# A change to a kernel

A Trainium2 kernel in Tile. Each change is traced through the code before it is run; then its result is given, and at the end why.

## The inputs

From the reference program:

~~~python
kernel_name = 'mk_seq_preln_d2_jaxref_r4_9938b0'
~~~

The reference program's inputs, by name, type and shape:

~~~text
L0_attn_x: float32 [4, 1024, 256]
L0_attn_W_qkv: float32 [256, 768]
L0_attn_W_out: float32 [256, 256]
L0_ffn_gate_w: float32 [256, 8]
L0_ffn_gate_b: float32 [8]
L0_ffn_rw1: float32 [8, 256, 512]
L0_ffn_rb1: float32 [8, 512]
L0_ffn_rw2: float32 [8, 256, 512]
L0_ffn_rb2: float32 [8, 512]
L0_ffn_rw3: float32 [8, 512, 256]
L0_ffn_rb3: float32 [8, 256]
L0_ffn_sw1: float32 [2, 256, 512]
L0_ffn_sb1: float32 [2, 512]
L0_ffn_sw2: float32 [2, 256, 512]
L0_ffn_sb2: float32 [2, 512]
L0_ffn_sw3: float32 [2, 512, 256]
L0_ffn_sb3: float32 [2, 256]
L1_attn_wq: float32 [256, 256]
L1_attn_bq: float32 [256]
L1_attn_wk: float32 [256, 256]
L1_attn_bk: float32 [256]
L1_attn_wv: float32 [256, 256]
L1_attn_bv: float32 [256]
L1_attn_wo: float32 [256, 256]
L1_attn_bo: float32 [256]
L1_attn_gamma: float32 [256]
L1_attn_beta: float32 [256]
L1_ffn_gate_w: float32 [256, 8]
L1_ffn_experts: float32 [8, 256, 256]
~~~

## The kernel

This version passes the check below. Parts that the changes do not touch are left out, as marked.

~~~python
from contextlib import ExitStack
import concourse.bass as bass
import concourse.tile as tile
from concourse import mybir
from concourse._compat import with_exitstack
from concourse.masks import make_identity
F32 = mybir.dt.float32
F32R = mybir.dt.float32r
BF16 = mybir.dt.bfloat16
I32 = mybir.dt.int32
U32 = mybir.dt.uint32
AF = mybir.ActivationFunctionType
ALU = mybir.AluOpType
AX = mybir.AxisListType
PSUM = bass.MemoryType.PSUM
P = 128
D = 256
NB = 4
S = 1024
# ... lines 20 to 24 left out
DH = 16
WIN = 64
E = 8
FF = 512
NF = FF // P
CAP = S // E
EPS = 1e-5
CLIP = 1e-6
NEG = -1e30
@with_exitstack
def two_layers(
# ... lines 36 to 57 left out
    bk: bass.AP,
# ... lines 59 to 67 left out
):
    nc = tc.nc
    mm = nc.tensor.matmul
    const = ctx.enter_context(tc.tile_pool(name="const", bufs=1))
    small = ctx.enter_context(tc.tile_pool(name="small", bufs=3))
# ... lines 73 to 75 left out
    def two_banks():
        return psa.tile([P, 1024], F32, tag="two", name="two")
# ... lines 78 to 81 left out
    def one_bank():
        turns.append(0)
        return acc_bank() if len(turns) % 2 else misc_bank()
    turns = []
    x_rows = x_in.rearrange("b s d -> (b s) d")
    out_rows = out.rearrange("b s d -> (b s) d")
# ... lines 88 to 92 left out
    ident = const.tile([P, P], F32, tag="ident", name="ident")
    make_identity(nc, ident)
    identb = const.tile([P, P], BF16, tag="identb", name="identb")
    make_identity(nc, identb)
# ... lines 97 to 100 left out
    nc.gpsimd.affine_select(
        out=dsel,
        in_=dsel,
        compare_op=ALU.not_equal,
        fill=1.0,
        base=-DH,
        pattern=[[-32, 4], [0, 32]],
        channel_multiplier=1,
    )
    minus_row = const.tile([P, 1], F32, tag="minus_row", name="minus_row")
    nc.vector.tensor_reduce(minus_row, dsel, AX.X, ALU.max, negate=True)
# ... lines 112 to 124 left out
    def normalise_steps(
        u: int, xnT, base: int, each=None, into=None, bank=one_bank
    ):
        for j in range(UT):
# ... lines 129 to 133 left out
            if each is not None:
                each(i, xn)
            tp = bank()
            for kc in range(2):
                nc.tensor.transpose(tp[:, kc * P : (kc + 1) * P], xn[:, kc * P : (kc + 1) * P], ident)
            nc.scalar.copy(
                xnT[:, :, (i - base) * P : (i - base + 1) * P],
# ... lines 141 to 143 left out
    with ExitStack() as lc:
        wpool = lc.enter_context(tc.tile_pool(name="a0_w", bufs=1))
        pool = lc.enter_context(tc.tile_pool(name="a0", bufs=2))
        ST = S // P
        WK = WIN + P
# ... lines 149 to 153 left out
        with tc.tile_pool(name="a0_raw", bufs=1) as rpool:
            for n in range(2):
# ... lines 156 to 159 left out
                )
                w_t = wpool.tile([P, 2, D], F32, name=f"wqk_t{n}")
                for kc in range(2):
                    for j in range(2):
                        half = slice(j * P, (j + 1) * P)
                        (nc.vector if j else nc.gpsimd).tensor_copy(
                            w_t[:, kc, half].rearrange("p (r g d) -> p g r d", r=4, d=DH),
                            w_raw[:, kc, half].rearrange("p (g r d) -> p g r d", r=4, d=DH),
                        )
# ... lines 169 to 184 stand in the diff
        nc.gpsimd.affine_select(
            out=spread.rearrange("p (r c) -> p r c", r=4)[:, :, :DH],
            in_=spread.rearrange("p (r c) -> p r c", r=4)[:, :, :DH],
            compare_op=ALU.not_equal, fill=1.0,
            base=0, pattern=[[-32, 4], [-1, DH]], channel_multiplier=1,
        )
        nc.vector.tensor_reduce(low_rows, spread, AX.X, ALU.max)
        q_buf, k_buf = [], []
        for n in range(2):
            q = wpool.tile([P, 4, S], F32, name=f"qT{n}")
            nc.gpsimd.memset(q[:, 1::2], 0.0)
            q_buf.append(q)
# ... lines 197 to 199 left out
            k_buf.append(k)
        vals = {}
        def project(u: int):
            b, uu = divmod(u, S // UN)
            ahead = list(range((u + 1) * UT, (u + 4) * UT)) if u in (1, 4) else []
            xnT = pool.tile([P, 2, UN], F32, tag="xnT", name="xnT_a0")
            yield from normalise_steps(u, xnT, u * UT, bank=misc_bank)
            cols = slice(uu * UN, (uu + 1) * UN)
            q, k = q_buf[b % 2], k_buf[b % 2]
            for n in range(2):
                for j in range(2):
                    ps = two_banks()[:, :UN]
                    for kc in range(2):
                        mm(
# ... lines 214 to 219 left out
                    if n:
# ... lines 221 to 224 left out
                        nc.scalar.copy(high, ps)
                    else:
                        high = q[:, 2 * j, cols]
                        nc.scalar.activation(high, ps, AF.Copy, scale=DH**-0.5)
                    for r in range(4):
                        nc.sync.dma_start(
                            out=(k if n else q)[32 * r : 32 * r + DH, 2 * j + 1, cols],
                            in_=high[32 * r + DH : 32 * r + 32],
# ... lines 233 to 237 left out
            for jp in range(UT // 2):
                ps = two_banks()
                for jj in range(2):
                    j = 2 * jp + jj
                    for kc in range(2):
                        mm(
# ... lines 244 to 249 left out
                for jj in range(2):
                    v = pool.tile([P, H, 32], F32, tag="v0", name="v0", bufs=11)
                    nc.gpsimd.memset(v[:, :, DH:], 1.0)
                    nc.vector.tensor_copy(
                        v[:, :, :DH],
                        ps[:, jj * 512 : jj * 512 + D].rearrange("p (h d) -> p h d", d=DH),
                    )
                    vals[u * UT + 2 * jp + jj] = v
                for t in ahead[:2]:
                    note(t)
                del ahead[:2]
                yield
            if u in (1, 4):
# ... lines 263 to 308 stand in the diff
            nc.tensor.transpose(ps[:H, :P], tops.pop(i).rearrange("p r g -> p (r g)"), ident)
            topT = small.tile([H, P], F32, tag="topT", name="topT")
            nc.vector.tensor_copy(topT, ps[:H, :P])
            for r in range(4):
                nc.sync.dma_start(
                    out=q_buf[b % 2][32 * r + DH : 32 * r + DH + 1, :, t * P : (t + 1) * P],
                    in_=topT[4 * r : 4 * r + 4, :],
                )
# ... lines 317 to 323 stand in the diff
            heads = pt.rearrange("p r g c -> p (r g) c")
            nc.gpsimd.affine_select(
                out=heads[:, :, :P], in_=heads[:, :, :P], compare_op=ALU.is_ge, fill=0.0,
                base=0, pattern=[[0, 8], [1, P]], channel_multiplier=-1,
            )
            nc.gpsimd.affine_select(
                out=heads[:, :, WIN:n], in_=heads[:, :, WIN:n], compare_op=ALU.is_ge, fill=0.0,
                base=-1, pattern=[[0, 8], [-1, n - WIN]], channel_multiplier=1,
            )
            return pt
        def sums(i: int, gp: int, pt, before, oT_ps):
            for gg in range(2):
                g = 2 * gp + gg
                for r in range(4):
                    mm(
                        oT_ps[32 * r : 32 * r + 32, g * P : (g + 1) * P],
                        lhsT=vals[i][:, 4 * g + r, :],
                        rhs=pt[:, r, gg, :P],
                        start=True,
                        stop=(before is None),
                        skip_group_check=True,
                    )
                if before is None:
                    continue
                for r in range(4):
                    mm(
                        oT_ps[32 * r : 32 * r + 32, g * P : g * P + WIN],
                        lhsT=vals[i - 1][:, 4 * g + r, :],
                        rhs=before[:, r, gg, P:],
                        start=False,
                        stop=True,
                        skip_group_check=True,
                    )
        def put_out(i: int, oT):
            ps = misc_bank()
            for g in range(4):
                nc.tensor.transpose(ps[:, g * P : (g + 1) * P], oT[:, g * P : (g + 1) * P], ident)
            by_head = ps.rearrange("p (h c) -> p h c", h=H)
            rec = small.tile([P, H, 1], F32, tag="rec0", name="rec0")
            nc.vector.reciprocal(rec[:, :, 0], by_head[:, :, DH])
            c = pool.tile([P, D], F32, tag="ctx", name="ctx0")
            nc.vector.tensor_tensor(
                c.rearrange("p (h d) -> p h d", h=H),
                by_head[:, :, :DH],
                rec.to_broadcast([P, H, DH]),
# ... lines 369 to 372 left out
            for kc in range(2):
                nc.tensor.transpose(ps[:, kc * P : (kc + 1) * P], c[:, kc * P : (kc + 1) * P], ident)
            cT = pool.tile([P, 2, P], F32, tag="cT", name="cT0")
            nc.scalar.copy(cT.rearrange("p k t -> p (k t)"), ps[:, :D])
            yield
            y_ps = misc_bank()
            for kc in range(2):
                mm(y_ps[:, :D], lhsT=cT[:, kc, :], rhs=wo_t[:, kc, :], start=(kc == 0), stop=(kc == 1))
# ... lines 381 to 384 left out
        def some(n: int):
            for _ in range(n):
                jobs = outs or between
                if jobs and next(jobs[0], jobs) is jobs:
# ... lines 389 to 398 left out
        for i in range(AHEAD):
            for gp in range(2):
                maxima(i, gp)
# ... lines 402 to 404 left out
        for i in range(NT + 1):
            if i % UT == 1:
# ... lines 407 to 409 left out
                between.clear()
# ... lines 411 to 415 left out
            for gp in range(2):
                if i < NT:
                    pts[i, gp] = weigh(i, gp)
                if i:
                    sums(
                        last, gp, pts[last, gp],
                        pts.get((last - 1, gp)) if last % ST else None, oT_ps,
                    )
                some(1)
                if m < NT:
                    maxima(m, gp)
                some(2 - gp)
# ... lines 428 to 430 left out
            if i:
                oT = work.tile([P, 512], F32, tag="oT", name="oT0", bufs=2)
                nc.scalar.copy(oT, oT_ps)
# ... lines 434 to 437 left out
    def paced(ins, other):
        tc.add_manual_dep(
            ins,
# ... lines 441 to 446 left out
    fdram = fc.enter_context(tc.tile_pool(name="f1_d", bufs=1, space=bass.MemoryType.DRAM))
    GB = 2
    GE = GB * E
    TB = S // P
    GT = GB * TB
# ... lines 452 to 454 left out
    nc.gpsimd.iota(expert_no_i, pattern=[[1, E]], base=0, channel_multiplier=0)
# ... lines 456 to 458 left out
    nc.vector.tensor_scalar(first_slot, expert_no, float(CAP), -1.0, ALU.mult, ALU.add)
    place1_i = fpool.tile([P, 1], I32, name="place1_i")
    nc.gpsimd.iota(place1_i, pattern=[[0, 1]], base=1, channel_multiplier=1)
# ... lines 462 to 465 left out
    y_d = [fdram.tile([E * CAP + 1, D], F32, name=f"y_d{b}") for b in range(NB)]
    rank_d = [fdram.tile([S * E, 1], F32, name=f"rank_d{b}") for b in range(GB)]
    none = fpool.tile([P, S * E // P], F32, name="none")
    nc.gpsimd.memset(none, 0.0)
    for b in range(GB):
        nc.gpsimd.dma_start(out=rank_d[b].rearrange("(p n) o -> p (n o)", p=P), in_=none)
    for b in range(NB):
        nc.gpsimd.dma_start(
            out=y_d[b][E * CAP :, :].rearrange("o (p n) -> (o p) n", p=4), in_=none[:4, :]
# ... lines 475 to 478 left out
    with ExitStack() as lc:
        wpool = ffn0.enter_context(tc.tile_pool(name="f0_w", bufs=1))
        spool = ffn0.enter_context(tc.tile_pool(name="f0_s", bufs=2))
# ... lines 482 to 515 left out
        nc.gpsimd.iota(down_i, pattern=[[-1, E]], base=E, channel_multiplier=0)
# ... lines 517 to 520 left out
        nc.gpsimd.affine_select(
            out=before_m, in_=before_m, compare_op=ALU.is_ge, fill=0.0,
            base=-1, pattern=[[1, P]], channel_multiplier=-1,
# ... lines 524 to 527 left out
        nc.gpsimd.iota(full_i, pattern=[[P, NT]], base=0, channel_multiplier=0)
# ... lines 529 to 655 left out
        first = load_expert(spool, sw1[0], sw2[0], sw3[0])
# ... lines 657 to 686 left out
        ps = one_bank()
        pos_ps = ps[:, : (NT + 1) * E].rearrange("p (i e) -> p i e", e=E)
        mm(
            pos_ps[:, :NT, :], lhsT=before_m, rhs=marks, start=True, stop=False,
            skip_group_check=True,
        )
        for i in range(NT):
            mm(
# ... lines 695 to 699 left out
                skip_group_check=True,
# ... lines 701 to 711 left out
        tiles = wpool.tile([P, 2, E], F32, name="tiles")
# ... lines 713 to 809 left out
        for t0, nt, n in order:
            cols = nt * P
            rows = slice(t0 * P, t0 * P + cols)
# ... lines 813 to 891 left out
    def gate_steps(i0: int, i1: int, bank, lag: int):
# ... lines 893 to 898 left out
        for t in range(i0, i1):
# ... lines 900 to 907 left out
            nc.gpsimd.dma_start(out=xn_d[t // TB][(t % TB) * P : (t % TB + 1) * P, :], in_=xn)
# ... lines 909 to 912 left out
        for j in range(0, i1 - i0, 2):
            pair = xns[j : j + 2]
            ps = bank()
            for h, xn in enumerate(pair):
                for kc in range(2):
                    c = (2 * h + kc) * P
                    nc.tensor.transpose(ps[:, c : c + P], xn[:, kc * P : (kc + 1) * P], ident)
            xT = gpool.tile([P, 4, P], F32, tag="xTg", name="xTg")
            n = 2 * len(pair)
            nc.scalar.copy(xT[:, :n, :].rearrange("p k t -> p (k t)"), ps[:, : n * P])
# ... lines 923 to 925 left out
        ps = bank()
        for j, xT in enumerate(xTs):
            for kc in range(2):
                mm(
# ... lines 930 to 943 left out
    def share_steps(g: int, bank, lag: int):
        mine = gates[:, g * GT : (g + 1) * GT, :]
        by_seq = mine.rearrange("p (b t) e -> p b t e", b=GB)
        for _ in range(8):
            part = small.tile([P, GB, E], F32, tag="part", name="part")
            nc.vector.tensor_reduce(part, by_seq.rearrange("p b t e -> p b e t"), AX.X, ALU.add)
            for _ in range(lag):
                yield 0
            ps = bank()
            mm(
                ps[:, :GE], lhsT=ones1, rhs=part.rearrange("p b e -> p (b e)"),
                start=True, stop=True,
            )
            rc = small.tile([P, GB, 1, E], F32, tag="rc", name="rc")
            nc.vector.reciprocal(rc[:, :, 0, :], ps[:, :GE].rearrange("p (b e) -> p b e", b=GB))
            nc.vector.tensor_tensor(by_seq, by_seq, rc.to_broadcast([P, GB, TB, E]), ALU.mult)
            rsum = small.tile([P, GT, 1], F32, tag="rsum", name="rsum")
            nc.vector.tensor_reduce(rsum[:, :, 0], mine, AX.X, ALU.add)
            nc.vector.reciprocal(rsum, rsum)
            nc.vector.tensor_tensor(mine, mine, rsum.to_broadcast([P, GT, E]), ALU.mult)
            yield 1
    last_xn = []
    def choose_steps(g: int, bank, chosen, after, parts: int = 1):
        by_tile = gpool.tile([P, TB, 2, GE], F32, tag="by_tile", name="by_tile", bufs=1)
        for n in range(2):
            nc.vector.tensor_copy(
                by_tile[:, :, n].rearrange("p t (b e) -> p t b e", b=GB),
                gates[:, g * GT : (g + 1) * GT, :].rearrange("p (b t) e -> p t b e", b=GB),
            )
        yield 0
        cur = gpool.tile([P, 4, S], F32, tag="cur", name="cur", bufs=1)
        for hf in range(2):
            ps = bank()
            for t in range(TB // 2):
                nc.tensor.transpose(
                    ps[:32, t * P : (t + 1) * P],
                    by_tile[:, hf * TB // 2 + t].rearrange("p n e -> p (n e)"),
                    ident,
                )
            nc.vector.tensor_copy(cur[:32, 0, hf * 512 : (hf + 1) * 512], ps[:32, :])
            yield 1
        top_v = gpool.tile([P, 4, 8], F32, tag="top_v", name="top_v", bufs=1)
        top_i = gpool.tile([P, 4, 8], U32, tag="top_i", name="top_i", bufs=1)
        top_f = gpool.tile([P, 4, 8], F32, tag="top_f", name="top_f", bufs=1)
        rounds = CAP // 8
        def of_round(k: int):
            return slice(32 * (k // 4), 32 * (k // 4) + 32), k % 4
        last = []
        def behind(do, *args, **kw):
            with ExitStack() as order:
                for ins in last:
                    order.enter_context(tc.issue_after(ins))
                last[:] = [do(*args, **kw).ins]
        for k in range(rounds):
# ... lines 998 to 1008 left out
            if (k + 1) % (rounds // parts):
                continue
            part = (k + 1) * parts // rounds - 1
            rows = slice(part * P // parts, (part + 1) * P // parts)
            for a in range(4):
                behind(
                    nc.vector.max_index,
                    out=top_i[rows, a, :], in_max=top_v[rows, a, :], in_values=cur[rows, a, :],
                )
                yield 0
            behind(nc.vector.tensor_copy, top_f[rows], top_i[rows])
            ps = bank()
            n = GE // parts
            for k0, top in enumerate((top_v, top_f)):
                for j in range(part * 4 // parts, (part + 1) * 4 // parts):
                    q = slice(32 * j, 32 * j + 32)
                    for h in range(parts):
                        row = 64 * h + 32 * (j % 2) if parts == 2 else 32 * j
                        with ExitStack() as order:
                            if part:
                                order.enter_context(tc.issue_after(newest["ranks"]))
                            mm(
                                ps[row : row + 32, k0 * n : (k0 + 1) * n],
                                lhsT=top[q].rearrange("p a i -> p (a i)"),
                                rhs=ident[q, 32 * j + h : 32 * j + GE : parts],
# ... lines 1034 to 1036 left out
            slot_gate = gpool.tile([P, n], F32, tag=f"slot_gate{part}", name="slot_gate", bufs=1)
            slot_tok = gpool.tile([P, n], F32, tag=f"slot_tok{part}", name="slot_tok", bufs=1)
            slot_row = gpool.tile([P, n], I32, tag=f"slot_row{part}", name="slot_row", bufs=1)
            nc.vector.tensor_copy(slot_tok, ps[:, n : 2 * n])
            nc.vector.tensor_copy(slot_row, slot_tok)
            nc.scalar.copy(slot_gate, ps[:, :n])
            chosen[g, part] = slot_gate, slot_tok, slot_row
            after()
            yield 1
    def take_rows(slots, columns, pool):
# ... lines 1047 to 1056 left out
        newest["rows"] = ga.ins
        return xgs
    def turned(xgs, pool):
        ps = one_bank()
        for h, xg in enumerate(xgs):
            for kc in range(2):
                c = (2 * h + kc) * P
                nc.tensor.transpose(ps[:, c : c + P], xg[:, kc * P : (kc + 1) * P], ident)
        xgT = pool.tile([P, 4, P], F32, tag="xgT", name="xgT", bufs=3)
        nc.scalar.copy(xgT.rearrange("p k t -> p (k t)"), ps)
        return xgT
    def experts_on(g: int, xgs, pool, w_all):
        slot_gate = chosen[g, 0][0]
        def product(m: int, xgT):
            ps = two_banks()
            for h in range(2):
                for kc in range(2):
                    mm(
                        ps[:, h * D : (h + 1) * D],
                        lhsT=xgT[:, 2 * h + kc, :],
                        rhs=w_all[:, (2 * m + h) % E, kc, :],
                        start=(kc == 0),
                        stop=(kc == 1),
                    )
            for h in range(2):
                b, e = divmod(2 * m + h, E)
                yg = pool.tile([P, D], F32, tag="yg", name="yg", bufs=4)
                nc.scalar.activation(
# ... lines 1085 to 1091 stand in the diff
                xgT = turned(xgs[2 * m : 2 * m + 2], pool)
            if m:
                product(m - 1, last)
            last = xgT
    def half_experts(g: int, part: int, m: int, xgs, pool, w_all):
        slot_gate = chosen[g, part][0]
        with ExitStack() as order:
            if part:
                order.enter_context(tc.issue_after(newest["ranks"]))
            xgT = turned(xgs, pool)
        ps = two_banks()
        for c in range(2):
            for kc in range(2):
                for h in range(2):
                    half = slice(64 * h, 64 * h + 64)
                    mm(
                        ps[half, c * D : (c + 1) * D],
                        lhsT=xgT[:, 2 * c + kc, half],
                        rhs=w_all[:, (2 * (m + c) + h) % E, kc, :],
                        start=(kc == 0),
                        stop=(kc == 1),
                    )
        for c in range(2):
            b = (m + c) // (E // 2)
            yg = pool.tile([P, D], F32, tag="yg", name="yg", bufs=4)
            nc.scalar.activation(
                yg, ps[:, c * D : (c + 1) * D], AF.Copy, scale=slot_gate[:, m + c : m + c + 1]
# ... lines 1119 to 1127 stand in the diff
        key = t3("key")
        nc.vector.tensor_scalar(key, rank, float(E), None, ALU.mult)
        nc.vector.tensor_tensor(key, key, expert_no.to_broadcast([P, n, E]), ALU.add)
        best = t3("best", 1)
        nc.vector.tensor_reduce(best[:, :, 0], key, AX.X, ALU.max)
        nc.vector.tensor_tensor(key, key, best.to_broadcast([P, n, E]), ALU.is_equal)
        nc.vector.tensor_tensor(rank, rank, first_slot.to_broadcast([P, n, E]), ALU.add)
        nc.vector.tensor_tensor(key, key, rank, ALU.mult)
        taken = t3("taken", 1)[:, :, 0]
        nc.vector.tensor_scalar(taken, best[:, :, 0], E - 0.5, None, ALU.is_gt)
        src_f = t3("src_f", 1)[:, :, 0]
        nc.vector.tensor_reduce(src_f, key, AX.X, ALU.add)
        nc.vector.scalar_tensor_tensor(
            src_f, src_f, -float(E * CAP), taken, ALU.add, ALU.mult
        )
        nc.vector.tensor_scalar(src_f, src_f, float(E * CAP), None, ALU.add)
# ... lines 1144 to 1152 stand in the diff
            in_=y_d[b][:, :],
# ... lines 1154 to 1160 stand in the diff
            nc.sync.dma_start(
                out=rank[:, b * TB : (b + 1) * TB, :],
                in_=rank_d[b].rearrange("(t p e) o -> p t (e o)", p=P, e=E),
            )
        return rank
    chosen = {}
    with ExitStack() as lc:
        wpool = lc.enter_context(tc.tile_pool(name="a1_w", bufs=1, side="right"))
        apool = lc.enter_context(tc.tile_pool(name="a1_e", bufs=2, side="right"))
# ... lines 1170 to 1178 left out
        for n, w in enumerate((wq, wk)):
# ... lines 1180 to 1182 left out
            nc.vector.tensor_scalar(
                w_t.rearrange("p k (d c) -> p k d c", c=H),
                w_raw.rearrange("p k (c d) -> p k d c", d=DH),
                1.0 if n else DH**-0.5, None, ALU.mult,
# ... lines 1187 to 1189 left out
        for n, b in enumerate((bq, bk)):
# ... lines 1191 to 1194 left out
        ps = one_bank()
        nc.tensor.transpose(ps[:, :4], b_raw, ident[:4, :4])
        b_col = wpool.tile([P, 4], F32, name="b1_col")
        nc.vector.tensor_copy(b_col, ps[:, :4])
        nc.vector.tensor_scalar(b_col[:, :2], b_col[:, :2], DH**-0.5, None, ALU.mult)
        bv_b = wpool.tile([P, 1, 8, DH], F32, name="bv_b")
        for c2 in range(2):
            nc.sync.dma_start(
                out=bv_b[64 * c2 : 64 * c2 + 64, 0],
                in_=bv.rearrange("(k c d) -> c k d", c=2, d=DH)[c2].partition_broadcast(64),
            )
        HR = 4 * DH
        q_ring, k_ring, top_ring = [], [], []
        def rings(wpool, pairs: int, tops: int):
# ... lines 1209 to 1212 left out
            for _ in range(tops):
# ... lines 1214 to 1217 left out
        minus = wpool.tile([P, P], F32R, name="minus")
        nc.vector.memset(minus.bitcast(F32), 0.0)
        for hh in range(2):
            nc.vector.memset(minus[HR * hh : HR * hh + 2].bitcast(F32), -1.0)
        halves, vals, normed = {}, {}, {}
        newest = {}
        def project(u: int):
            xnT = normed[u] = apool.tile([P, 2, UN], F32, tag="xnT", name="xnT_a1", bufs=1)
            for jp in range(UT // 2):
# ... lines 1227 to 1236 left out
                for kc in range(2):
                    for j, xn in enumerate(xns):
                        c = (2 * kc + j) * P
                        nc.tensor.transpose(ps[:, c : c + P], xn[:, kc * P : (kc + 1) * P], ident)
                nc.scalar.copy(
# ... lines 1242 to 1245 left out
            for n, w_t in enumerate(wqk_t):
                ps = two_banks()
                for g in range(2):
                    for kc in range(2):
                        mm(
# ... lines 1251 to 1265 left out
                d = dram.tile([HU, 2, DH, H, HN], F32, tag=f"halves{n}", name=f"halves{n}")
# ... lines 1267 to 1274 left out
        def values(u: int):
            xnT = normed.pop(u)
            v_t = pool.tile([P, HU, 8, 32], F32, tag="v_t", name="v_t")
            nc.gpsimd.memset(v_t.rearrange("p h k c -> p (h k) c")[:, :, DH:], 1.0)
            for hq in range(HU // 4):
                ps = misc_bank()
                for hh in range(4):
                    t0 = (4 * hq + hh) * HN
                    for kc in range(2):
                        for c2 in range(2):
                            mm(
                                ps[64 * c2 : 64 * c2 + 64, hh * P : (hh + 1) * P],
                                lhsT=xnT[:, kc, t0 : t0 + HN],
                                rhs=wv_t[:, kc].rearrange("p (k c d) -> p c k d", c=2, d=DH)[:, c2],
# ... lines 1289 to 1291 left out
                nc.vector.tensor_tensor(
                    v_t[:, 4 * hq : 4 * hq + 4, :, :DH],
                    ps.rearrange("p (h k d) -> p h k d", k=8, d=DH),
                    bv_b.to_broadcast([P, 4, 8, DH]),
# ... lines 1296 to 1299 left out
        def load(p: int):
            u, i = divmod(p, UT)
            q_st, k_st = q_ring[p % RING].bitcast(F32), k_ring[p % RING].bitcast(F32)
            for hh in range(2):
# ... lines 1304 to 1306 left out
                for m in range(2):
                    row = HR * hh + 2 * DH * m
                    nc.sync.dma_start(out=q_st[row : row + 2 * DH], in_=q_d)
                    for row in (row, row + DH):
                        nc.sync.dma_start(
                            out=k_st[row : row + DH], in_=k_d[DH * m : DH * m + DH]
                        )
        def maxima(p: int, j: int, kk: int, tops):
            q_st, k_st = q_ring[p % RING], k_ring[p % RING]
            sc = two_banks().rearrange("p (h c) -> p h c", h=2)
            for hh in range(2):
                rows = slice(HR * hh, HR * hh + HR)
                mm(
                    sc[:, hh],
                    lhsT=q_st[rows, j * P : (j + 1) * P],
                    rhs=k_st[rows, kk * 512 : (kk + 1) * 512],
# ... lines 1323 to 1325 left out
            newest["vector"] = nc.vector.tensor_reduce(tops[:, :, j, kk], sc, AX.X, ALU.max).ins
        def max_rows(p: int, tops):
            top = small.tile([P, 2 * 8], F32, tag="top", name="top")
            nc.vector.tensor_reduce(
                top, tops.rearrange("p h j k -> p (h j) k"), AX.X, ALU.max
            )
            ps = misc_bank()
            nc.tensor.transpose(ps[:16, :P], top, ident)
            split = small.tile([16, 2, P], F32R, tag="top_split", name="top_split")
            nc.scalar.copy(split[:, 0, :], ps[:16, :P])
# ... lines 1336 to 1348 left out
        def scores(p: int, k: int, rp: int):
# ... lines 1350 to 1352 left out
            for top in range(2):
                for hh in range(2):
                    rows = slice(HR * hh, HR * hh + HR)
# ... lines 1356 to 1365 left out
        def sums(p: int, k: int, hh: int, pts, oT_ps):
            n = 2 * p + hh
            for r in range(4):
                newest["tensor"] = mm(
# ... lines 1370 to 1374 left out
                    skip_group_check=True,
# ... lines 1376 to 1460 left out
            at = gpool.tile([P, GB, E], F32, tag="at", name="at", bufs=1)
# ... lines 1462 to 1501 left out
        def maxima_step(m: int, kk: int):
# ... lines 1503 to 1505 left out
            if j == 0 and kk == 0:
                top_parts[p] = small.tile([P, 2, KT, 2], F32, tag="tops", name="tops")
# ... lines 1508 to 1510 left out
        pools = {"yr": f0pool}
        landing, whole = [], []
        def fetch(i: int, k: int, behind=None):
            yr = pools["yr"].tile([P, D], F32, tag="yr0", name="yr0", bufs=6)
            ga = nc.gpsimd.indirect_dma_start(
                out=yr[:, :],
# ... lines 1517 to 1520 left out
            if behind is not None:
                paced(ga.ins, behind)
            landing.append((i, k, yr))
        def take(lag: int):
            while len(landing) > lag:
                i, k, yr = landing.pop(0)
                nc.vector.scalar_tensor_tensor(
                    x_t[i], yr, weight[k][:, i, :], x_t[i], ALU.mult, ALU.add
# ... lines 1529 to 1535 left out
        def fetches():
            note_some()
            yield 0
            for i, k in to_fetch:
                fetch(i, k, newest["scalar"])
# ... lines 1541 to 1583 left out
        gpool = fc.enter_context(tc.tile_pool(name="f1", bufs=2))
# ... lines 1585 to 1590 left out
        for n, a in enumerate((gamma, beta, bo)):
# ... lines 1592 to 1600 left out
        pools["yr"] = pool
        aside.append(fetches())
        before, oT_ps = None, None
        for s in range(NP * KT + 1):
            p, k = divmod(s, KT)
# ... lines 1606 to 1618 left out
            for half in range(2):
# ... lines 1620 to 1622 left out
                if s:
                    sums(*divmod(s - 1, KT), half, before, oT_ps)
                some(half == 0 and k % 4 == 0)
            before = pts
            if k == 0 and s:
                oT = work.tile([P, 4, 2, HN], F32, tag="oT", name="oT1", bufs=2)
                nc.scalar.copy(
# ... lines 1630 to 1637 left out
    with ExitStack() as lc:
        wpool = lc.enter_context(tc.tile_pool(name="f2_w", bufs=1))
# ... lines 1640 to 1643 left out
        paced(
            nc.gpsimd.iota(place_i, pattern=[[1, S]], base=0, channel_multiplier=0).ins, last_xn[0]
# ... lines 1646 to 1650 left out
        for h in range(2):
            slot_i = wpool.tile([P, 2, E // 2], I32, name=f"slot_i{h}")
            nc.gpsimd.iota(
                slot_i, pattern=[[64, 2], [0, E // 2]], base=1 - 64 * h, channel_multiplier=1
            )
            half = slice(64 * h, 64 * h + 64)
            for part in range(2):
                nc.gpsimd.tensor_scalar(
                    slot_col.rearrange("p n m e -> p n (m e)")[half, part, h :: E + 2],
                    slot_i[half, part, :], 0.5 + 0.5 * part, None, ALU.mult,
                )
        RB = 32 * (GB - 1) + E
        sums_to = wpool.tile([RB, 1 + S], F32, name="sums_to")
        nc.gpsimd.memset(sums_to, 0.0)
        nc.gpsimd.memset(sums_to[:, 0:1], -0.5 * (64 * 65 // 2))
        minus = wpool.tile([RB, RB], F32, name="minus")
        nc.gpsimd.tensor_scalar(minus, ident[:RB, :RB], -1.0, None, ALU.mult)
# ... lines 1668 to 1670 left out
        columns = [(n // E, n) for n in range(GE)]
        xgs0 = take_rows(chosen[0, 0], columns, pool)
        run(share_steps(1, one_bank, 0))
        ready = []
        choose = choose_steps(1, one_bank, chosen, lambda: ready.append(0), 2)
        for _ in range(4):
            next(choose)
        experts_on(0, xgs0, pool, w_all)
        for _ in range(8):
            next(choose)
        src_row = sources(read_ranks(), GT)
        rest = iter([(b, t) for b in range(GB) for t in range(TB)])
        def some_back(n: int):
# ... lines 1684 to 1690 stand in the diff
            tok = chosen[1, part][1][:, m : m + 1]
            hot = pool.tile([P, S], BF16, tag="hot", name="hot", bufs=3)
            if part:
                nc.vector.tensor_scalar(hot, place, tok, None, ALU.is_equal)
            else:
                nc.scalar.activation(hot, place, AF.Sign, bias=half_less[:, m : m + 1])
            b, mb = divmod(m, E // 2)
            for hf in range(2):
                newest["ranks"] = mm(
# ... lines 1700 to 1706 stand in the diff
        while not ready:
            next(choose)
        half_less = wpool.tile([P, E], F32, name="half_less")
        nc.vector.tensor_scalar(half_less, chosen[1, 0][1], -1.0, 0.5, ALU.mult, ALU.add)
        xgs = take_rows(chosen[1, 0], columns, pool)
        for m in range(0, E, 2):
            half_experts(1, 0, m, xgs[m : m + 2], pool, w_all)
            for c in range(2):
                ranks_of(0, m + c)
# ... lines 1716 to 1730 stand in the diff
        some_back(2)
        src_rows = []
        for b in range(GB):
            for m in range(b * E // 2, (b + 1) * E // 2, 2):
                for c in range(2):
                    ranks_of(1, m + c)
                half_experts(1, 1, m, xgs[m : m + 2], pool, w_all)
            mine = slice(32 * b, 32 * b + E)
            rankT = pool.tile([P, S], F32, tag="rankT", name="rankT")
            nc.scalar.copy(rankT[mine], rank_ps[mine, :])
            ps = one_bank()
            for t in range(TB):
                nc.tensor.transpose(
                    ps[:, t * E : (t + 1) * E], rankT[mine, t * P : (t + 1) * P],
# ... lines 1745 to 1756 stand in the diff
    "L0_ffn_rw1", "L0_ffn_rb1", "L0_ffn_rw2", "L0_ffn_rb2", "L0_ffn_rw3", "L0_ffn_rb3",
    "L0_ffn_sw1", "L0_ffn_sb1", "L0_ffn_sw2", "L0_ffn_sb2", "L0_ffn_sw3", "L0_ffn_sb3",
    "L1_attn_wq", "L1_attn_bq", "L1_attn_wk", "L1_attn_bk", "L1_attn_wv", "L1_attn_bv",
    "L1_attn_wo", "L1_attn_bo", "L1_attn_gamma", "L1_attn_beta",
    "L1_ffn_gate_w", "L1_ffn_experts",
]
_OUTS = [((NB, S, D), "float32")]
def kernel(**inputs):
    import numpy as _np
# ... lines 1766 to 1775 left out
    for i, (shape, dtype) in enumerate(_OUTS):
# ... lines 1777 to 1783 left out
~~~

## The check

Each version is built for the chip and then run in the instruction-level simulator with its race detector on. The run must end, and the outputs must be finite and agree with the reference within bounds. A version can fail by a data race, a semaphore race, a deadlock, NaN or inf, wrong values, a read of memory that it has not written, or a refusal by the build. The simulator fills memory that was never written with NaN and refuses most reads of bytes that still belong to an earlier tile. Tile gives a tile its slot at its first write; tiles of one tag take their slots in the order in which the code first writes them, while other ready work may be reordered; a deadlock over slots is found when the kernel is built.

## Change 1, to the kernel above

~~~diff
--- before.py
+++ after.py
@@ -169,16 +169,16 @@
                 wqk_t.append(w_t)
         wo_t = wpool.tile([P, 2, D], F32, name="wo0_t")
         nc.scalar.dma_start(out=wo_t, in_=w_out.rearrange("(k p) e -> p k e", p=P))
-        mask_q = wpool.tile([P, 2, WK], BF16, name="mask_q")
+        mask_q = wpool.tile([P, 2, P], BF16, name="mask_q")
         nc.gpsimd.memset(mask_q, 0.0)
-        nc.gpsimd.affine_select(
-            out=mask_q, in_=mask_q, compare_op=ALU.is_ge, fill=NEG,
-            base=-1, pattern=[[0, 2], [1, WK]], channel_multiplier=-1,
-        )
-        nc.gpsimd.affine_select(
-            out=mask_q, in_=mask_q, compare_op=ALU.is_ge, fill=NEG,
-            base=WIN, pattern=[[0, 2], [-1, WK]], channel_multiplier=1,
-        )
+        for h in range(2):
+            for base, sign in ((-1, 1), (WIN, -1)):
+                rows = slice(WIN * h, WIN * h + WIN)
+                nc.gpsimd.affine_select(
+                    out=mask_q[rows], in_=mask_q[rows], compare_op=ALU.is_ge, fill=NEG,
+                    base=base, pattern=[[0, 2], [sign, P]], channel_multiplier=-sign,
+                )
+        nc.gpsimd.memset(mask_q[:WIN, 1, :WIN], NEG)
         low_rows = wpool.tile([P, 1], F32, name="low_rows")
         spread = wpool.tile([P, P], F32, name="spread")
         nc.gpsimd.memset(spread, 0.0)
@@ -263,46 +263,65 @@
                 for t in ahead:
                     note(t)
                 roots((u + 1) * UT, (u + 4) * UT)
-        def products(mask, lo: int, n: int, gp: int, left, l0: int, right, r0: int):
+        def products(n: int, gp: int, i: int):
+            b, t = divmod(i, ST)
             scs = [two_banks(), two_banks()]
-            banks = [scs[r // 2][:, (r % 2) * 512 : (r % 2) * 512 + 2 * WK] for r in range(4)]
-            parts = [bk.rearrange("p (g c) -> p g c", g=2)[:, :, lo : lo + n] for bk in banks]
-            if mask is not None:
-                for part in parts:
-                    mm(
-                        part, lhsT=identb, rhs=mask[:, :, lo : lo + n], start=True, stop=False,
-                        skip_group_check=True,
-                    )
-            rows = 32 if mask is None else DH
             for gg in range(2):
                 g = 2 * gp + gg
                 for r in range(4):
+                    rows = slice(32 * r, 32 * r + 32)
+                    c = (r % 2) * 512 + gg * WK
                     mm(
-                        parts[r][:, gg, :],
-                        lhsT=left[32 * r : 32 * r + rows, g, l0 : l0 + P],
-                        rhs=right[32 * r : 32 * r + rows, g, r0 : r0 + n],
-                        start=(mask is None and gg == 0),
+                        scs[r // 2][:, c : c + n],
+                        lhsT=k_buf[b % 2][rows, g, t * P : t * P + P],
+                        rhs=q_buf[b % 2][rows, g, t * P : t * P + n],
+                        start=(gg == 0),
                         stop=(gg == 1),
                         skip_group_check=True,
                     )
             return [
                 sc.rearrange("p (r c) -> p r c", r=2)[:, :, : 2 * WK].rearrange(
                     "p r (g c) -> p r g c", g=2
-                )[:, :, :, lo : lo + n]
+                )[:, :, :, :n]
                 for sc in scs
             ]
         tops = {}
         def maxima(i: int, gp: int):
             b, t = divmod(i, ST)
-            lo = 0 if t else WIN
             q, k = q_buf[b % 2], k_buf[b % 2]
-            scs = products(mask_q, lo, WK - lo, gp, q, t * P, k, t * P - WIN + lo)
+            scs = [two_banks(), two_banks()]
+            for gg in range(2):
+                g = 2 * gp + gg
+                for h in range(2):
+                    first = (t - 1) * P + WIN * (h + 1)
+                    for r in range(4):
+                        bank = scs[r // 2][WIN * h : WIN * h + WIN]
+                        c = (r % 2) * 512 + gg * P
+                        for c0, n, key in (
+                            [(c, P, first)] if first >= 0 else [(c, WIN, 0), (c + WIN, WIN, 0)]
+                        ):
+                            mm(
+                                bank[:, c0 : c0 + n],
+                                lhsT=q[32 * r : 32 * r + DH, g, t * P + WIN * h : t * P + WIN * h + WIN],
+                                rhs=k[32 * r : 32 * r + DH, g, key : key + n],
+                                start=(gg == 0 and c0 == c),
+                                stop=(gg == 1),
+                                skip_group_check=True,
+                            )
             if gp == 0:
                 tops[i] = small.tile([P, 4, 4], F32, tag="top0", name="top0")
+            mask = mask_q[:, 1:] if t == 0 else mask_q[:, :1]
+            masked = pool.tile([P, 4, 2, P], F32, tag="masked", name="masked")
             for ab in range(2):
-                nc.vector.tensor_reduce(
-                    tops[i][:, 2 * ab : 2 * ab + 2, 2 * gp : 2 * gp + 2], scs[ab], AX.X, ALU.max
-                )
+                nc.vector.tensor_tensor(
+                    masked[:, 2 * ab : 2 * ab + 2],
+                    scs[ab].rearrange("p (r c) -> p r c", r=2)[:, :, : 2 * P].rearrange(
+                        "p r (g c) -> p r g c", g=2
+                    ),
+                    mask.rearrange("p (o g) c -> p o g c", o=1).to_broadcast([P, 2, 2, P]),
+                    ALU.add,
+                )
+            nc.vector.tensor_reduce(tops[i][:, :, 2 * gp : 2 * gp + 2], masked, AX.X, ALU.max)
         def put_maxima(i: int):
             b, t = divmod(i, ST)
             ps = misc_bank()
@@ -317,7 +336,7 @@
         def weigh(i: int, gp: int):
             b, t = divmod(i, ST)
             n = WK if t < ST - 1 else P
-            scs = products(None, 0, n, gp, k_buf[b % 2], t * P, q_buf[b % 2], t * P)
+            scs = products(n, gp, i)
             pt = pool.tile([P, 4, 2, WK], F32, tag=f"pT{gp}", name=f"pT{gp}", bufs=3)
             for ab in range(2):
                 nc.scalar.activation(pt[:, 2 * ab : 2 * ab + 2, :, :n], scs[ab], AF.Exp)
@@ -1085,7 +1104,7 @@
                     yg, ps[:, h * D : (h + 1) * D], AF.Copy,
                     scale=slot_gate[:, 2 * m + h : 2 * m + h + 1],
                 )
-                nc.scalar.dma_start(out=y_d[g * GB + b][e * CAP : (e + 1) * CAP, :], in_=yg)
+                nc.sync.dma_start(out=y_d[g * GB + b][e * CAP : (e + 1) * CAP, :], in_=yg)
         last = None
         for m in range(GE // 2 + 1):
             if m < GE // 2:
@@ -1119,9 +1138,9 @@
             )
             for h in range(2):
                 row = ((2 * (m + c) + h) % E) * CAP + 64 * part
-                nc.scalar.dma_start(
+                newest["outputs"] = nc.sync.dma_start(
                     out=y_d[g * GB + b][row : row + 64, :], in_=yg[64 * h : 64 * h + 64, :]
-                )
+                ).ins
     def sources(rank, n: int):
         def t3(name, e=E):
             return gpool.tile([P, GT, e], F32, tag=name, name=name, bufs=2)[:, :n]
@@ -1144,9 +1163,10 @@
         src_row = gpool.tile([P, GT], I32, tag="src_row", name="src_row", bufs=2)[:, :n]
         newest["numbers"] = nc.vector.tensor_copy(src_row, src_f).ins
         return src_row
-    def back(b: int, t: int, src_row, n: int, adder, queue, rows):
+    taken = []
+    def back(b: int, t: int, src_row, n: int, adder, rows):
         i = b * TB + t
-        yr = rows.tile([P, D], F32, tag="yr", name="yr", bufs=16)
+        yr = rows.tile([P, D], F32, tag=f"yr{b // GB}", name="yr", bufs=16)
         nc.gpsimd.indirect_dma_start(
             out=yr[:, :],
             out_offset=None,
@@ -1154,7 +1174,12 @@
             in_offset=bass.IndirectOffsetOnAxis(ap=src_row[:, n : n + 1], axis=0),
         )
         adder.tensor_tensor(yr, yr, x_t[i], ALU.add)
-        queue.dma_start(out=out_rows[i * P : (i + 1) * P, :], in_=yr)
+        taken.append((i, yr))
+    def put_taken():
+        with tc.issue_after(newest["outputs"]):
+            for i, yr in taken:
+                nc.sync.dma_start(out=out_rows[i * P : (i + 1) * P, :], in_=yr)
+        taken.clear()
     def read_ranks():
         rank = gpool.tile([P, GT, E], F32, tag="rank", name="rank", bufs=1)
         for b in range(GB):
@@ -1684,7 +1709,7 @@
             with tc.issue_after(newest["rows"]):
                 for _ in range(n):
                     b, t = next(rest)
-                    back(b, t, src_row, b * TB + t, nc.gpsimd, nc.sync, pool)
+                    back(b, t, src_row, b * TB + t, nc.gpsimd, pool)
         columns = [(GB + m // (E // 2), m) for m in range(E)]
         rank_ps = two_banks()
         def ranks_of(part: int, m: int):
@@ -1700,7 +1725,7 @@
                     rank_ps[32 * b : 32 * b + E, hf * 512 : (hf + 1) * 512],
                     lhsT=slot_col[:, part, mb, :],
                     rhs=hot[:, hf * 512 : (hf + 1) * 512],
-                    start=(part == 0 and mb == 0),
+                    start=(mb == 0),
                     stop=(mb == E // 2 - 1),
                 ).ins
         some_back(7)
@@ -1716,15 +1741,21 @@
             next(choose)
         for b in range(GB):
             nc.scalar.copy(sums_to[32 * b : 32 * b + E, 1:], rank_ps[32 * b : 32 * b + E, :])
-        for hf in range(2):
-            for k, one in enumerate((ident, minus)):
-                mm(
-                    rank_ps[:RB, hf * 512 : (hf + 1) * 512],
-                    lhsT=one[:RB, :RB],
-                    rhs=sums_to[:, hf * 512 + 1 - k : (hf + 1) * 512 + 1 - k],
-                    start=(k == 0),
-                    stop=False,
-                )
+        rank_half = gpool.tile([P, GB, TB * E], F32, tag="rank_half", name="rank_half", bufs=1)
+        for b in range(GB):
+            ps = one_bank()
+            mine = slice(32 * b, 32 * b + E)
+            for t in range(TB):
+                for k, one in enumerate((ident, minus)):
+                    mm(
+                        ps[:, t * E : (t + 1) * E],
+                        lhsT=sums_to[mine, t * P + 1 - k : (t + 1) * P + 1 - k],
+                        rhs=one[mine, mine],
+                        start=(k == 0),
+                        stop=(k == 1),
+                    )
+            nc.scalar.copy(rank_half[:, b], ps[:, : TB * E])
+        put_taken()
         some_back(7)
         run(choose)
         xgs = take_rows(chosen[1, 1], columns, pool)
@@ -1745,12 +1776,16 @@
                     ident[mine, mine],
                 )
             rank = gpool.tile([P, TB, E], F32, tag="rank1", name="rank1")
-            nc.scalar.copy(rank.rearrange("p n e -> p (n e)"), ps[:, : TB * E])
+            nc.vector.tensor_tensor(
+                rank.rearrange("p n e -> p (n e)"), ps[:, : TB * E],
+                rank_half[:, b], ALU.add,
+            )
             src_rows.append(sources(rank, TB))
         with tc.issue_after(newest["numbers"]):
             for b in range(GB):
                 for t in range(TB):
-                    back(GB + b, t, src_rows[b], t, nc.vector, nc.sync, pool)
+                    back(GB + b, t, src_rows[b], t, nc.vector, pool)
+        put_taken()
 _INS = [
     "L0_attn_x", "L0_attn_W_qkv", "L0_attn_W_out",
     "L0_ffn_gate_w", "L0_ffn_gate_b",
~~~

### Trace

1. Hunks in order.
- `mask_q` shrinks to [P, 2, P] BF16, built per 64-row half by `affine_select`, plus a memset of `[:WIN, 1, :WIN]`.
- `products` loses the mask matmul; keys stationary, queries moving, 32 rows; tag "two".
- `maxima` writes scores by 64-partition halves into two "two" tiles, adds the mask on VectorE into new tag "masked" [P, 4, 2, P], then one reduce.
- `weigh` calls the new `products`.
- Two `y_d` stores move from `nc.scalar` to `nc.sync`; the second is kept as `newest["outputs"]`.
- `back` uses tags "yr0"/"yr1" with `bufs=16`; output stores are deferred to `put_taken`.
- `ranks_of` sets `start=(mb == 0)` for both parts.
- New `rank_half` from matmuls into `one_bank()`; added to `rank` later; two `put_taken()` calls.

2. Mask values. The selects keep where base + multiplier·p + pattern·c ≥ 0. With p counted from the slice start, row p of a half keeps c ≥ p+1 and c ≤ p+64. In `maxima`, half h has query t·128+64h+p and key `first`+c = t·128+64h−64+c. Kept keys run from query−63 to query, the window of the old mask (c−p−1 ≥ 0, 64+p−c ≥ 0, key t·128−64+c).
Is p slice-relative for h=1? If it were absolute, rows 64..127 would keep c in 65..127 or nothing, and the subtracted maximum would be −1e30 for the last row. The Trainium skill does not say how `affine_select` numbers channels. One printed line bears on it: the `iota` with `base=1 - 64 * h` runs over all P partitions and is sliced afterwards, which settles nothing. The skill's page "DVE: scalar operands, raw-bit mode, write accounting and state across instructions" counts engine channels from an instruction's start partition, but for VectorE. This stays an open risk, leaning relative.

3. The t=0 case. For h=0, `first` = −64, so two pieces of 64 columns both read keys 0..63. `mask_q[:, 1:]` has columns 0..63 at NEG for rows 0..63; columns 64..127 keep c−64 ≤ p, causal. For h=1, `first` = 0, keys 0..127, kept p+1..p+64. For t=7, h=1: `first` = 896, keys 896..1023, inside S. The mask slice is [P, 1, P]; `o=1` gives [P, 1, 1, P], broadcast to [P, 2, 2, P], matching `masked[:, 2ab:2ab+2]`. One PSUM input, one SBUF input, legal on VectorE.

4. PSUM flags in `maxima`. Bank index is (r//2, r%2), so each row tile r has its own bank; halves h use quadrants 0–1 and 2–3. For gg=0 the first piece has `start=True`. The Trainium skill, "PSUM — Partial Sum Buffer", states that this clears the written-bits of the whole bank on the quadrants written, and that a later matmul without the flag overwrites where the bit is clear. The second t=0 piece (columns 64..127) and gg=1 (columns 128..255) therefore overwrite. Columns 0..255 of all 128 partitions are written before the add reads `[: 2 * P]`. Operands: K=16 at row 32r, M=64 at column 0 or 64, N ≤ 128. Row tiles r and r+1 land in different banks of one tile, as in the old `parts`; no bank receives two row tiles.

5. `products`. Columns (r%2)·512 + gg·192, n = 192 or 128, end at 384 ≤ 512. `start=(gg == 0)`, 32 rows, the same operands as the old call with `mask=None`, `lo=0`. The arithmetic is unchanged. The reduce writes `tops[i][:, :, 2gp:2gp+2]`, [P, 4, 2], from [P, 4, 2, P]. "masked" adds 2 × 4096 bytes per partition; the a0 total cannot be formed from the printed lines.

6. Slots of "yr0". GB·TB = 16 tiles: `some_back(7)`, `some_back(7)`, `some_back(2)`, with 16 slots, so no tile waits for a release. "yr1" has 16 tiles and 16 slots. The pool grows by 16 × 1024 = 16384 bytes, and `rank_half` by 2·64·4 = 512 bytes. The lines defining `pool` there are left out, so the total against the limit cannot be formed; a space refusal is possible. Lines 1511–1514 use tag "yr0" with `bufs=6` in `f0pool` and in the layer-1 `pool`; the last scope opens after line 1638 and rebinds names in lines left out, so a tag clash cannot be traced.

7. Name `taken`. `sources` assigns a local `taken = t3(...)`, which shadows the new list only inside `sources`. `back` and `put_taken` see the list. `newest` is bound at line 1223 in the enclosing function, and `newest["outputs"]` is first set by `half_experts(1, 0, ...)` in the loop at line 1712, before the first `put_taken()`.

8. Can `issue_after(newest["outputs"])` close a cycle? First call: 7 stores of group 0 follow the last part-0 `y_d` store on the sync queue. That store needs `yg`, `xgs` and PSUM, none of which depends on an output store, as no "yr0" slot is reused. Second call: 9 + 16 = 25 stores follow the last part-1 `y_d` store; the gathers for b=2,3 read `y_d` after those stores anyway. "yg" (4 slots) is released by its own stores. The edges point one way only. All 32 tiles are stored: 7 + 25.

9. Moved `y_d` stores. `y_d` tiles come from a DRAM pool, so Tile orders the indirect gather `in_=y_d[b][:, :]` after the stores whatever queue issues them. No cast is involved, F32 to F32, legal on SP.

10. `rank_half`. `sums_to[mine, 1:]` holds the part-0 sums; column 0 holds the constant. For t, k=0 reads columns t·128+1..(t+1)·128, k=1 reads t·128..(t+1)·128−1; t=7 ends at index 1024 of 1025. With the data stationary (K=8, M=128) and `ident[mine, mine]` moving, the output [128, 8] is the transposed difference, the same quantity the old code put into `rank_ps[:RB]`. `minus` here is [40, 40] F32; `mine` = 0:8 and 32:40 fit, and both operands start at the same partition. Groups per t are sequential: start at k=0 clears bits but keeps the finished columns' data, k=1 accumulates on its own columns. Each b takes its own `one_bank()` tile, so the two row tiles use different banks or are ordered by the slot release. Columns 0..63 are all written before the copy.

11. Part 1 ranks. `start=(mb == 0)` now opens a fresh group in quadrant b, bank hf, after the ScalarE copies into `sums_to`, a write-after-read that Tile tracks. mb=1..3 accumulate. `rankT[mine]` holds part 1 only, its transpose plus `rank_half[:, b]` equals the old sum, in small exact integers. Shapes [P, 64] agree.

12. Weighing. No certain fault appears. Open risks, in the order they would be met: a space refusal from 16 KiB more of "yr" or 8 KiB of "masked", then the channel numbering of `affine_select` on rows 64..127. The riskiest new access is the VectorE read of the score banks in `maxima`, closed by `start=(gg == 0 and c0 == c)` with every column up to 255 written. The forecast is a pass.

Verdict before the run: it passes the check (chance of passing: 66 in 100).

### Result

The version passed the check. It also gave the right result on a Trainium2 chip.

## Why change 1 passed

A near version failed with a data race:

~~~text
PsumBankConflict: PSUM bank conflict (core 0): PE WRITE(misc_21762) and the earlier PE WRITE(misc_21762) both use PSUM bank 6, partitions 0-31, and nothing orders them: the earlier instruction is PE instruction #10953 and engine PE is only synchronized with PE instructions through #10933. PSUM collision: two Tensor Engine matmuls from different row tiles (stationary operands at SBUF partitions 0 and 32, tiling mode 32x128) write the same PSUM bank quadrant (partitions 0-127 and 0-127) without ordering. The PE array runs different row tiles of one tiling mode concurrently; on trn2 this is NRT error 1004 (PSUM_COLLISION) at 4 or more fp32 columns per matmul and silently wrong sums at 1-2 colum [cut]
~~~

From that version to this one:

~~~diff
--- before.py
+++ after.py
@@ -1742,11 +1742,12 @@
         for b in range(GB):
             nc.scalar.copy(sums_to[32 * b : 32 * b + E, 1:], rank_ps[32 * b : 32 * b + E, :])
-        ps = one_bank()
+        rank_half = gpool.tile([P, GB, TB * E], F32, tag="rank_half", name="rank_half", bufs=1)
         for b in range(GB):
+            ps = one_bank()
             mine = slice(32 * b, 32 * b + E)
             for t in range(TB):
                 for k, one in enumerate((ident, minus)):
                     mm(
-                        ps[:, (b * TB + t) * E : (b * TB + t + 1) * E],
+                        ps[:, t * E : (t + 1) * E],
                         lhsT=sums_to[mine, t * P + 1 - k : (t + 1) * P + 1 - k],
                         rhs=one[mine, mine],
@@ -1754,6 +1755,5 @@
                         stop=(k == 1),
                     )
-        rank_half = gpool.tile([P, GT, E], F32, tag="rank_half", name="rank_half", bufs=1)
-        nc.scalar.copy(rank_half.rearrange("p n e -> p (n e)"), ps[:, : GT * E])
+            nc.scalar.copy(rank_half[:, b], ps[:, : TB * E])
         put_taken()
         some_back(7)
@@ -1779,5 +1779,5 @@
             nc.vector.tensor_tensor(
                 rank.rearrange("p n e -> p (n e)"), ps[:, : TB * E],
-                rank_half[:, b * TB : (b + 1) * TB].rearrange("p n e -> p (n e)"), ALU.add,
+                rank_half[:, b], ALU.add,
             )
             src_rows.append(sources(rank, TB))
~~~

The tightest place is the new `rank_half` block. Its matmuls take `lhsT=sums_to[mine, ...]` with `mine` = 0:8 for b=0 and 32:40 for b=1: two row tiles, each writing 128 output partitions, 8 fp32 columns per matmul.

The deciding rule comes from the Trainium skill, "PSUM — Partial Sum Buffer", and the message agrees with it: different row tiles of one tiling mode may not write one bank and 32-partition quadrant at the same time, even in disjoint columns, and issue order on TensorE does not separate them.

The near version called `ps = one_bank()` once, before `for b in range(GB)`. b=0 wrote columns 0..63 and b=1 columns 64..127 of one bank. The message shows that: both writes on `misc_21762`, bank 6, stationary operands at partitions 0 and 32. They are these two b groups, since the diff between the two versions changes no other matmul and the fault is gone. At 8 columns the rule gives error 1004 on the chip (not run).

This version has `ps = one_bank()` inside the loop. `one_bank` alternates `acc_bank()` and `misc_bank()`, so each row tile gets its own tile, emptied by its own `nc.scalar.copy(rank_half[:, b], ...)`.

The kernel before the change was safe because `lhsT=one[:RB, :RB]` covered both groups in one operand starting at partition 0. `maxima` and `products` hold by the same rule: `scs[r // 2]` and `(r % 2) * 512` give each r a bank.

The trace in hindsight. Step 10 decided it: "Each b takes its own `one_bank()` tile". Step 12 ranked the read in `maxima` as riskiest instead; the near version broke at `rank_half`.

Step 4 is false in "Row tiles r and r+1 land in different banks of one tile": r=1 is in `scs[0]`, r=2 in `scs[1]`. Four tiles of rows still get four banks.

The result settles the space doubts of steps 5 and 6 and the "yr0" tag doubt of step 6, all resting on left-out lines. Step 2 guessed slice-relative channel numbering; absolute numbering would mask row 127 wholly, so the right chip result supports the guess.

To carry over. When a change makes data at different start partitions (0, 32, ...) the stationary operand of neighbouring matmuls, check that those which write the same output partitions write different PSUM banks or are ordered. Disjoint columns of one bank do not separate row tiles that write the same output partitions.
